# A change to a kernel

A Trainium2 kernel in raw Bass for eight cores. Each change is traced through the code before it is run; then its result is given, and at the end why.

## The inputs

From the reference program:

~~~python
kernel_name = 'mk_sandwich_d1_jaxref_1024_6b115f'
def setup_inputs(seed: int = 0):
    np.random.seed(seed)
    _w = jnp.asarray
    def _L0_attn_setup():
        import jax, jax.numpy as jnp
        import numpy as np
        N_HEADS = 16
        key = jax.random.key(seed)
        k_x, k_q, k_k, k_v, k_o = jax.random.split(key, 5)
        N, S, D = (8, 4096, 1024)
        scale = 0.02
        return {'x': jax.random.normal(k_x, (N, S, D), dtype=jnp.float32), 'Wq': jax.random.normal(k_q, (D, D), dtype=jnp.float32) * scale, 'Wk': jax.random.normal(k_k, (D, D), dtype=jnp.float32) * scale, 'Wv': jax.random.normal(k_v, (D, D), dtype=jnp.float32) * scale, 'Wo': jax.random.normal(k_o, (D, D), dtype=jnp.float32) * scale, 'bo': jnp.zeros((D,), dtype=jnp.float32)}
    _L0_attn_in = _L0_attn_setup()
    def _L0_ffn_setup():
        import jax, jax.numpy as jnp
        import numpy as np
        from jax import lax
        T, B, I, M, O = (256, 64, 1024, 1024, 1024)
        def _xavier(key, shape):
            fan_out, fan_in = shape
            limit = float(np.sqrt(6.0 / (fan_in + fan_out)))
            return jax.random.uniform(key, shape, jnp.float32, -limit, limit)
        key = jax.random.key(seed)
        ks = jax.random.split(key, 9)
        x = jax.random.normal(ks[0], (T, B, I), jnp.float32)
        return {'x': x, 'wf': _xavier(ks[1], (M, I)), 'uf': _xavier(ks[2], (M, M)), 'bf': jnp.zeros((M,), jnp.float32), 'wi': _xavier(ks[3], (M, I)), 'ui': _xavier(ks[4], (M, M)), 'bi': jnp.zeros((M,), jnp.float32), 'wc': _xavier(ks[5], (M, I)), 'uc': _xavier(ks[6], (M, M)), 'bc': jnp.zeros((M,), jnp.float32), 'wo': _xavier(ks[7], (O, I)), 'uo': _xavier(ks[8], (O, M)), 'bo': jnp.zeros((O,), jnp.float32), 'in_c': jnp.zeros((M,), jnp.float32)}
    _L0_ffn_in = _L0_ffn_setup()
    _d = {
        "L0_attn_x": _L0_attn_in["x"],
        "L0_attn_Wq": _L0_attn_in["Wq"],
        "L0_attn_Wk": _L0_attn_in["Wk"],
        "L0_attn_Wv": _L0_attn_in["Wv"],
        "L0_attn_Wo": _L0_attn_in["Wo"],
        "L0_attn_bo": _L0_attn_in["bo"],
        "L0_ffn_wf": _L0_ffn_in["wf"],
        "L0_ffn_uf": _L0_ffn_in["uf"],
        "L0_ffn_bf": _L0_ffn_in["bf"],
        "L0_ffn_wi": _L0_ffn_in["wi"],
        "L0_ffn_ui": _L0_ffn_in["ui"],
        "L0_ffn_bi": _L0_ffn_in["bi"],
        "L0_ffn_wc": _L0_ffn_in["wc"],
        "L0_ffn_uc": _L0_ffn_in["uc"],
        "L0_ffn_bc": _L0_ffn_in["bc"],
        "L0_ffn_wo": _L0_ffn_in["wo"],
        "L0_ffn_uo": _L0_ffn_in["uo"],
        "L0_ffn_bo": _L0_ffn_in["bo"],
        "L0_ffn_in_c": _L0_ffn_in["in_c"],
    }
    _x0 = _d["L0_attn_x"]
    _d["L0_attn_x"] = jax.random.normal(jax.random.fold_in(jax.random.key(seed), 1), (8, 4096, 1024), dtype=_x0.dtype)
    del _x0
    return _d
~~~

## The kernel

This version passes the check below. Parts that the changes do not touch are left out, as marked.

~~~python
import numpy as np
import ml_dtypes
import concourse.bass as bass
import concourse.mybir as mybir
from concourse.bass_utils import run_bass_kernel_spmd
F32 = mybir.dt.float32
BF16 = mybir.dt.bfloat16
AF = mybir.ActivationFunctionType
AL = mybir.AluOpType
AX = mybir.AxisListType.X
D = 1024
NB = 8
NT = 4
NCORES = 8
EPS = 1e-5
NG = 128
FW = ("wf", "uf", "wi", "ui", "wc", "uc", "wo2", "uo2")
def head_groups():
    return ([("V", 0, i // 2, i % 2) for i in range(8)]
            + [("K", 0, i // 2, i % 2) for i in range(8)]
            + [("Q", 0, i // 2, i % 2) for i in range(8)])
def slot_groups(G):
    if G >= NG:
        return {128: [("Z", 7, 2, 0), ("Z", 7, 2, 1)],
                130: [("Z", 7, 3, 0), ("Z", 7, 3, 1)]}.get(G, [])
    n, s = G // 16, G % 16
    out = []
    zt, zh = s // 4, s % 4
    if zh < 2:
        if zt < 2:
            if n > 0:
                out.append(("Z", n - 1, 2 + zt, zh))
        else:
            out.append(("Z", n, zt - 2, zh))
    if n < NB - 1:
        first = (s // 4) * 6 + (0, 1, 2, 4)[zh]
        for i in range(first, first + (1 if zh < 2 else 2)):
            if i < 8:
                out.append(("V", n + 1, i // 2, i % 2))
            elif i < 16:
                out.append(("K", n + 1, (i - 8) // 2, i % 2))
            else:
                out.append(("Q", n + 1, (i - 16) // 2, i % 2))
    return out
BIG = head_groups() + [k for G in range(NG + 3) for k in slot_groups(G)]
BN = {k: b for b, k in enumerate(BIG)}
ACT_CNT = []
DVE_CNT = []
# ... lines 49 to 51 left out
def hpos(hq):
    if hq < 16:
        return (hq // 4) * 4 + (hq + 2) % 4
    return hq
def hq_xw(v, half):
    return 4 * v + half if v < 4 else 16 + 2 * (v - 4) + half
def hq_cu(tt, half):
    return 4 * tt + 2 + half
def build():
    nc = bass.Bass("TRN2", target_bir_lowering=False)
    def din(name, shape, dt=F32):
        return nc.dram_tensor(name, shape, dt, kind="ExternalInput").ap()
    def dscr(name, shape, dt):
        return nc.dram_tensor(name, shape, dt, kind="Internal").ap()
    x_d = din("x", [32, 128, D])
    xr_d = din("xr", [32, 128, D])
    wq_d, wk_d, wv_d, wo_d = (din(n, [D, D]) for n in ("wqT", "wkT", "wvT", "woT"))
    bo_d = din("bo", [1, D])
    fw_d = [din(n + "T", [D, D]) for n in FW]
    bias_d = [din(n, [128, 8]) for n in ("bfv", "biv", "bcv", "incv")]
# ... lines 72 to 74 left out
    id_d = din("ident", [128, 128], BF16)
    out_d = nc.dram_tensor("out", [32, 128, D], F32, kind="ExternalOutput").ap()
    v_scr = dscr("v_scr", [32, 128, D], BF16)
# ... lines 78 to 81 left out
    BASE = 16512
    pos = [BASE]
    def region(size):
        o = pos[0]
        pos[0] += size
        assert pos[0] <= 229368
        return o
    def at(name, shape, dt, off):
        return nc.alloc_sbuf_tensor_at(name, shape, dt, offset=off)
    oWQ, oWK, oWV, oWO = (region(16384) for _ in range(4))
# ... lines 92 to 95 left out
    oVT = region(16384)
    oP = region(12288)
    oBO = region(4096)
    oXR = region(8192)
    oM = region(2048)
    wq, wk, wv, wo = (at(n, [128, 8192], BF16, o) for n, o in
                      (("wq", oWQ), ("wk", oWK), ("wv", oWV), ("wo", oWO)))
    qst = [at(f"qst{i}", [128, 8192], BF16, o) for i, o in enumerate((oQ0, oQ1))]
    kst = [at(f"kst{i}", [128, 8192], BF16, o) for i, o in enumerate((oK0, oK1))]
    xin = [at(f"xin{i}", [128, D], F32, oXZ + 4096 * i) for i in range(2)]
    zb = [at(f"zb{i}", [128, D], F32, oXZ + 8192 + 4096 * i) for i in range(2)]
    xln = [at(f"xln{i}", [128, D], BF16, oXLN + 2048 * i) for i in range(2)]
    xT = [at(f"xT{i}", [128, 4096], BF16, oXT + 8192 * i) for i in range(2)]
    vtok = [at(f"vtok{i}", [128, D], BF16, oVT + 2048 * i) for i in range(2)]
    vst = [at(f"vst{i}", [128, 16, 128], BF16, oVT + 4096 + 4096 * i) for i in range(3)]
    p32 = [at(f"p32_{i}", [128, 512], F32, oP + 2048 * i) for i in range(2)]
    pn = [at(f"pn{i}", [128, 512], BF16, oP + 4096 + 1024 * i) for i in range(2)]
    pt = [at(f"pt{i}", [128, 512], BF16, oP + 6144 + 1024 * i) for i in range(2)]
    zT = [at(f"zT{i}", [128, D], BF16, oP + 8192 + 2048 * i) for i in range(2)]
    bo_bc = at("bo_bc", [128, D], F32, oBO)
    xrb = [at(f"xrb{i}", [128, D], F32, oXR + 4096 * i) for i in range(2)]
    mo = [oM]
    def misc(name, shape, dt):
        n = shape[1] * (4 if dt is F32 else 2)
        o = mo[0]
        mo[0] += (n + 31) // 32 * 32
        assert mo[0] <= oM + 2048
        return at(name, shape, dt, o)
    ident = misc("ident_sb", [128, 128], BF16)
    bvec = [misc(f"bvec{i}", [128, 8], F32) for i in range(4)]
    hb = [misc(f"hb{i}", [128, 8], F32) for i in range(2)]
    c02 = misc("c02", [128, 8], F32)
    mhalf = misc("mhalf", [128, 1], F32)
    nm = [misc(f"nm{i}", [128, 4], F32) for i in range(2)]
    ls = [misc(f"ls{i}", [128, 4], F32) for i in range(2)]
    rl = [misc(f"rl{i}", [128, 4], F32) for i in range(2)]
    bst = [misc(f"bst{i}", [128, 12], F32) for i in range(2)]
    mv = [misc(f"mv{i}", [128, 2], F32) for i in range(2)]
    rs_ = [misc(f"rstd{i}", [128, 1], F32) for i in range(2)]
    bst1 = [misc(f"bst1_{i}", [128, 12], F32) for i in range(2)]
    mv1 = [misc(f"mv1_{i}", [128, 2], F32) for i in range(2)]
    rs1 = [misc(f"rstd1_{i}", [128, 1], F32) for i in range(2)]
    nmr1 = [misc(f"nmr1_{i}", [128, 1], F32) for i in range(2)]
    bst2 = [misc(f"bst2_{i}", [128, 12], F32) for i in range(2)]
    mv2 = [misc(f"mv2_{i}", [128, 2], F32) for i in range(2)]
    rs2 = [misc(f"rstd2_{i}", [128, 1], F32) for i in range(2)]
    fwt = [at(n, [128, 8192], BF16, o) for n, o in
           zip(FW, (oWV, oWK, oWQ, oQ0, oK0, oQ1, oK1, oXZ))]
    gat = [[at(f"{n}{i}", [128, 512], F32, oP + 6144 * i + 2048 * j)
            for j, n in enumerate(("tf", "ti", "tg"))] for i in range(2)]
    cst = at("cst", [128, 4096], F32, oWO)
    cbf = [at(f"cbf{i}", [128, 4096], BF16, oVT + 8192 * i) for i in range(2)]
    cu = [at(f"cu{i}", [128, D], F32, oWO + 4096 * i) for i in range(4)]
    hbuf = [at(f"hbuf{i}", [128, D], F32, oP + 4096 * i) for i in range(3)]
    h1 = [at(f"h1_{i}", [128, D], F32, (oQ0, oQ1, oK0)[i // 4] + 4096 * (i % 4))
          for i in range(12)]
    hx = {5: at("hx5", [128, 4096], BF16, oWV), 4: at("hx4", [128, 4096], BF16, oWV + 8192),
          3: at("hx3", [128, 4096], BF16, oWK), 2: at("hx2", [128, 4096], BF16, oWK + 8192),
          1: at("hx1", [128, 4096], BF16, oWQ), 0: at("hx0", [128, 4096], BF16, oWQ + 8192),
          7: xT[1], 6: xT[0]}
    def ps(name):
        return nc.alloc_psum_tensor(name, [128, 512], F32)
    big = [ps(f"ps_big{i}") for i in range(3)]
    psS = [ps(f"ps_s{i}") for i in range(2)]
    psO = [ps(f"ps_o{i}") for i in range(2)]
    psT = nc.alloc_psum_tensor("ps_t", [128, 1024], BF16)
    fbank = [big[0], big[1], big[2], psS[0]]
    hbank = [big[0], big[1], big[2], psS[0], psS[1], psO[0]]
    def sem(name):
        return nc.alloc_semaphore(name)
    d_x = [sem(f"d_x{i}") for i in range(2)]
    d_c = sem("d_c")
    d_w = {k: sem(f"d_w{k}") for k in "VKQZ"}
    d_vs = [sem(f"d_vs{i}") for i in range(2)]
    d_vl = [sem(f"d_vl{i}") for i in range(3)]
    d_zs = [sem(f"d_zs{i}") for i in range(2)]
    d_pre = [sem(f"d_pre{i}") for i in range(8)]
    d_fw = [sem(f"d_fw{i}") for i in range(8)]
    d_lz = [sem(f"d_lz{i}") for i in range(2)]
    d_x1 = [sem(f"d_x1_{i}") for i in range(2)]
    d_xs = [sem(f"d_xs{i}") for i in range(2)]
    d_b2 = sem("d_b2")
# ... lines 178 to 180 left out
    s_ms, s_cst = sem("s_ms"), sem("s_cst")
    s_bs, s_bn, s_rs, s_ap = sem("s_bs"), sem("s_bn"), sem("s_rs"), sem("s_ap")
    s_t1, s_t1e = sem("s_t1"), sem("s_t1e")
    s_big, e_act, e_dve = sem("s_big"), sem("e_act"), sem("e_dve")
    s_s, s_rm, s_exp, s_rc, s_nrm = (sem(n) for n in ("s_s", "s_rm", "s_exp", "s_rc", "s_nrm"))
    s_tr, s_pv, s_oe = sem("s_tr"), sem("s_pv"), sem("s_oe")
# ... lines 187 to 190 left out
    s_ve, p_ve1, p_ve2, h_ve = (sem(n) for n in ("s_ve", "p_ve1", "p_ve2", "h_ve"))
    s_mh = sem("s_mh")
    s_f, g_ev, s_A, s_B, s_S, s_cb = (sem(n) for n in ("s_f", "g_ev", "s_A", "s_B", "s_S", "s_cb"))
    s_h, h_ev, h_th, h_bs, h_bn = (sem(n) for n in ("s_h", "h_ev", "h_th", "h_bs", "h_bn"))
    h_r, h_m, h_ap, h_po = (sem(n) for n in ("h_r", "h_m", "h_ap", "h_po"))
    ZLAST = {u: BN[("Z", u // 4, u % 4, 1)] for u in range(32)}
    def tensor(t):
        def group(key):
            kind, n, i, half = key
            b = BN[key]
            bank = big[b % 3]
            if b >= 3:
                if BIG[b - 3][0] != "Z":
                    t.wait_ge(e_act, ACT_CNT[b - 3])
                if BIG[b - 3][0] != "V":
                    t.wait_ge(e_dve, DVE_CNT[b - 3])
            if kind == "V":
                if half == 0:
                    t.wait_ge(s_t1e, n * 4 + i + 1)
                    if n == 0 and i == 0:
                        t.wait_ge(d_w["V"], 16)
                for ft in range(8):
                    mm = t.matmul(bank[:], xT[n % 2][:, ft * 512 + i * 128:ft * 512 + (i + 1) * 128],
                                  wv[:, ft * D + half * 512:ft * D + half * 512 + 512],
                                  start=ft == 0, stop=ft == 7)
            elif kind in "KQ":
                w = wk if kind == "K" else wq
                if i == 0:
                    t.wait_ge(s_t1e, n * 4 + 2 * half + 2)
                    if n == 0 and half == 0:
                        t.wait_ge(d_w[kind], 16)
                for e in range(2):
                    c = 2 * i + e
                    for ft in range(8):
                        mm = t.matmul(bank[:, e * 256:(e + 1) * 256],
                                      w[:, ft * D + c * 128:ft * D + (c + 1) * 128],
                                      xT[n % 2][:, ft * 512 + half * 256:ft * 512 + half * 256 + 256],
                                      start=ft == 0, stop=ft == 7)
            else:
                u = n * 4 + i
                if half == 0:
                    t.wait_ge(s_oe, 2 * u + 2)
                    if u == 0:
                        t.wait_ge(d_w["Z"], 16)
                for ft in range(8):
                    mm = t.matmul(bank[:], zT[u % 2][:, ft * 128:(ft + 1) * 128],
                                  wo[:, ft * D + half * 512:ft * D + half * 512 + 512],
                                  start=ft == 0, stop=ft == 7)
            mm.then_inc(s_big, 1)
        def scores(G):
            n = G // 16
            if G % 16 == 0:
                t.wait_ge(e_act, ACT_CNT[BN[("Q", n, 3, 1)]])
                t.wait_ge(e_dve, DVE_CNT[BN[("Q", n, 3, 1)]])
            if G == 0:
                t.wait_ge(d_c, 16 * 10)
            if G >= 2:
                t.wait_ge(s_exp, G - 1)
            tt, uu = (G % 16) // 4, G % 4
            for par in range(2):
                for e in range(2):
                    pk = par * 2 + e
                    base = (tt * 128 + par * 64 + (2 * uu + e) * 8) * 16
                    mm = t.matmul(psS[G % 2][:, pk * 128:(pk + 1) * 128],
                                  qst[n % 2][0:72, base:base + 128],
# ... lines 256 to 258 left out
        def values(G):
# ... lines 260 to 262 left out
            if uu == 0:
                t.wait_ge(d_vl[u % 3], 32 * (u // 3 + 1))
            if G % 2 == 0 and k >= 2:
                t.wait_ge(s_oe, k - 1)
            for e in range(2):
# ... lines 268 to 270 left out
                                  vst[u % 3][:, par * 8 + a, :],
                                  pt[G % 2][:, (par * 2 + e) * 128:(par * 2 + e + 1) * 128],
                                  start=par == 0, stop=par == 1)
            mm.then_inc(s_pv, 1)
        def flip1(u):
            t.wait_ge(s_ap, u + 1)
            if u >= 1:
                t.wait_ge(s_t1e, u)
            if u == 0:
                t.wait_ge(d_c, 16 * 10)
            for ft in range(8):
                mm = t.transpose(psT[:, ft * 128:(ft + 1) * 128],
                                 xln[u % 2][:, ft * 128:(ft + 1) * 128], ident[:])
            mm.then_inc(s_t1, 1)
        def flip2(u):
            t.wait_ge(p_ap, u + 1)
            if u >= 1:
                t.wait_ge(p_t2e, u)
            else:
                t.wait_ge(s_t1e, 32)
            for ft in range(8):
                mm = t.transpose(psT[:, ft * 128:(ft + 1) * 128],
                                 xln[u % 2][:, ft * 128:(ft + 1) * 128], ident[:])
            mm.then_inc(p_t2, 1)
        for u in range(4):
            flip1(u)
        for i, key in enumerate(head_groups()):
            group(key)
            if i in (1, 3, 5, 7):
                flip1(4 + i // 2)
        for G in range(NG + 3):
            n, s = G // 16, G % 16
            gs = slot_groups(G)
            if len(gs) > 0:
                group(gs[0])
            if G < NG:
                scores(G)
            if len(gs) > 1:
                group(gs[1])
            if 2 <= G < NG + 2:
                values(G - 2)
            if G < NG and s % 4 == 3:
                if n < 6:
                    flip1((n + 2) * 4 + s // 4)
                elif n == 6:
                    flip2(s // 4)
# ... lines 317 to 356 left out
        def h_free(hq):
            if hq < 4:
                t.wait_ge(g_ev, 189 + hq)
            elif hq >= 6:
                t.wait_ge(h_ev, hpos(hq - 6) + 1)
# ... lines 362 to 387 left out
                                  start=m2 == 0, stop=m2 == 7)
                mm.then_inc(s_h, 1)
        for v in range(32):
            xw(v)
            if v < 4:
                cuo(v)
    def vector(v):
        def stats1(u):
            r = u % 2
            v.wait_ge(d_x[r], 16 * (u // 2 + 1))
            v.bn_stats(bst[r][:, 0:6], xin[r][:, 0:512])
            v.bn_stats(bst[r][:, 6:12], xin[r][:, 512:1024]).then_inc(s_bs, 1)
            v.wait_ge(s_bs, u + 1)
            v.bn_aggr(mv[r][:], bst[r][:]).then_inc(s_bn, 1)
        def apply1(u):
            r = u % 2
            v.wait_ge(s_rs, u + 1)
            if u >= 2:
                v.wait_ge(s_t1, u - 1)
            v.tensor_scalar(xln[r][:], xin[r][:], mv[r][:, 0:1], rs_[r][:],
                            AL.subtract, AL.mult).then_inc(s_ap, 1)
        def flip1_out(u):
            n, tt = u // 4, u % 4
            v.wait_ge(s_t1, u + 1)
            dst = xT[n % 2][:].rearrange("p (f t) -> p f t", f=8)[:, :, tt * 128:(tt + 1) * 128]
            v.tensor_copy(dst, psT[:].rearrange("p (f t) -> p f t", f=8)).then_inc(s_t1e, 1)
        def evict(key):
            kind, n, i, half = key
            b = BN[key]
            bank = big[b % 3]
            if kind == "V":
                return
            v.wait_ge(s_big, b + 1)
            if kind == "Z":
                u = n * 4 + i
                if half == 0 and u >= 2:
                    v.wait_ge(d_zs[u % 2], 16 * (u // 2))
                if u == 0:
                    v.wait_ge(d_c, 16 * 10)
                c = slice(half * 512, half * 512 + 512)
                v.tensor_tensor(zb[u % 2][:, c], bank[:], bo_bc[:, c],
                                AL.add).then_inc(e_dve, 1)
            else:
                st = kst if kind == "K" else qst
                dst = st[n % 2][0:64, :].rearrange("p (t h) -> p t h", h=16)[
                    :, half * 256:(half + 1) * 256, 8 + 2 * i:10 + 2 * i]
                src = bank[64:128, :].rearrange("p (c t) -> p t c", c=2)
                if kind == "K":
                    v.tensor_copy(dst, src).then_inc(e_dve, 1)
                else:
                    v.tensor_scalar(dst, src, 0.125, None, AL.mult).then_inc(e_dve, 1)
        def recip(G):
            v.wait_ge(s_exp, G + 1)
            v.reciprocal(rl[G % 2][:], ls[G % 2][:]).then_inc(s_rc, 1)
        def rowmax(G):
            v.wait_ge(s_s, G + 1)
            v.reduce_max(nm[G % 2][:], psS[G % 2][:].rearrange("p (k c) -> p k c", k=4),
                         axis=AX, negate=True).then_inc(s_rm, 1)
        def ptrans(G):
            v.wait_ge(s_nrm, G + 1)
            if G >= 2:
                v.wait_ge(s_pv, G - 1)
            v.transpose(pt[G % 2][:], pn[G % 2][:]).then_inc(s_tr, 1)
        def post_stats(u):
            r = u % 2
            v.wait_ge(d_lz[r], 32 * (u // 2 + 1))
            v.bn_stats(bst1[r][:, 0:6], xin[r][:, 0:512])
            v.bn_stats(bst1[r][:, 6:12], xin[r][:, 512:1024]).then_inc(p_bs1, 1)
            v.wait_ge(p_bs1, u + 1)
            v.bn_aggr(mv1[r][:], bst1[r][:]).then_inc(p_bn1, 1)
        def post_x1(u):
            r = u % 2
            v.wait_ge(p_n1, u + 1)
            v.tensor_tensor(xrb[r][:], xrb[r][:], xin[r][:], AL.add).then_inc(p_x1, 1)
            v.wait_ge(p_x1, u + 1)
            v.bn_stats(bst2[r][:, 0:6], xrb[r][:, 0:512])
            v.bn_stats(bst2[r][:, 6:12], xrb[r][:, 512:1024]).then_inc(p_bs2, 1)
            v.wait_ge(p_bs2, u + 1)
            v.bn_aggr(mv2[r][:], bst2[r][:]).then_inc(p_bn2, 1)
        def post_apply(u):
            r = u % 2
            v.wait_ge(p_r2, u + 1)
            if u >= 2:
                v.wait_ge(p_t2, u - 1)
            else:
                v.wait_ge(s_t1, 31 + u)
            v.tensor_scalar(xln[r][:], xrb[r][:], mv2[r][:, 0:1], rs2[r][:],
                            AL.subtract, AL.mult).then_inc(p_ap, 1)
        def flip2_out(u):
            n, tt = u // 4, u % 4
            v.wait_ge(p_t2, u + 1)
            if tt == 0 and n >= 2:
                v.wait_ge(d_xs[n % 2], 16 * (n // 2))
            dst = xT[n % 2][:].rearrange("p (f t) -> p f t", f=8)[:, :, tt * 128:(tt + 1) * 128]
            v.tensor_copy(dst, psT[:].rearrange("p (f t) -> p f t", f=8)).then_inc(p_t2e, 1)
        stats1(0)
        for u in range(8):
            if u < 7:
                stats1(u + 1)
            apply1(u)
            if u >= 1:
                flip1_out(u - 1)
        flip1_out(7)
        v.wait_ge(d_c, 16 * 10)
        v.tensor_scalar(hb[0][:], bvec[0][:], 0.5, None, AL.mult)
        v.tensor_scalar(hb[1][:], bvec[1][:], 0.5, None, AL.mult)
        v.tensor_scalar(c02[:], bvec[3][:], 2.0, None, AL.mult).then_inc(s_cst, 1)
        for key in head_groups():
            evict(key)
        for G in range(NG + 3):
            n, s = G // 16, G % 16
            gs = slot_groups(G)
            if 1 <= G <= NG:
                recip(G - 1)
            if len(gs) > 0:
                evict(gs[0])
            if G < NG:
                rowmax(G)
            if 1 <= G <= NG:
                ptrans(G - 1)
            if len(gs) > 1:
                evict(gs[1])
            if G < NG:
                tt = s // 4
                if n < 6:
                    u = (n + 2) * 4 + tt
                    if s % 4 == 0:
                        if u > 8:
                            flip1_out(u - 1)
                        stats1(u)
                    elif s % 4 == 2:
# ... lines 519 to 534 left out
        v.tensor_copy(cbf[0][:].rearrange("p (m t) -> p m t", m=8),
                      bvec[3][:].unsqueeze(2).to_broadcast([128, 8, 512])).then_inc(s_c0, 1)
        for n in range(NB):
            for k in range(24):
                if k % 3 == 2:
# ... lines 540 to 542 left out
                    S_ = cst[:, mt * 512:(mt + 1) * 512]
# ... lines 544 to 571 left out
        def h_add(w):
            for half in range(2):
                hq = hq_xw(w, half)
                c = slice(half * 512, half * 512 + 512)
                v.wait_ge(s_h, hq + 1)
                if half == 0 and w >= 3:
                    v.wait_ge(h_po, w - 2)
                v.tensor_tensor(hbuf[w % 3][:, c], hbank[hq % 6][:], cu[w % 4][:, c],
                                AL.add).then_inc(h_ev, 1)
        def h_stats(w):
            r = w % 2
            v.wait_ge(h_th, w + 1)
            v.bn_stats(bst[r][:, 0:6], hbuf[w % 3][:, 0:512])
            v.bn_stats(bst[r][:, 6:12], hbuf[w % 3][:, 512:1024]).then_inc(h_bs, 1)
            v.wait_ge(h_bs, w + 1)
            v.bn_aggr(mv[r][:], bst[r][:]).then_inc(h_bn, 1)
        v.wait_ge(s_cb, 64)
        v.wait_ge(d_b2, 16)
        for w in range(32):
            if w < 4:
                for half in range(2):
                    hq = hq_cu(w, half)
                    c = slice(half * 512, half * 512 + 512)
                    v.wait_ge(s_h, hq + 1)
                    v.tensor_tensor(cu[w][:, c], hbank[hq % 6][:], bo_bc[:, c],
                                    AL.add).then_inc(h_ev, 1)
                v.wait_ge(h_ev, 4 * w + 2)
# ... lines 599 to 602 left out
    def scalar(a):
        def evict(key):
            kind, n, i, half = key
            b = BN[key]
            bank = big[b % 3]
            if kind == "Z":
                return
            a.wait_ge(s_big, b + 1)
            if kind == "V":
                u = n * 4 + i
                if half == 0 and u >= 2:
                    a.wait_ge(d_vs[u % 2], 16 * (u // 2))
                a.copy(vtok[u % 2][:, half * 512:half * 512 + 512], bank[:]).then_inc(e_act, 1)
            else:
                st = kst if kind == "K" else qst
                dst = st[n % 2][0:64, :].rearrange("p (t h) -> p t h", h=16)[
                    :, half * 256:(half + 1) * 256, 2 * i:2 * i + 2]
                a.activation(dst, bank[0:64, :].rearrange("p (c t) -> p t c", c=2), AF.Copy,
                             scale=1.0 if kind == "K" else 0.125).then_inc(e_act, 1)
        def exps(G):
            a.wait_ge(s_rm, G + 1)
            if G >= 2:
                a.wait_ge(s_nrm, G - 1)
            for pk in range(4):
                c = slice(pk * 128, (pk + 1) * 128)
                ex = a.activation(p32[G % 2][:, c], psS[G % 2][:, c], AF.Exp,
                                  bias=nm[G % 2][:, pk:pk + 1],
                                  accum_out=ls[G % 2][:, pk:pk + 1])
            ex.then_inc(s_exp, 1)
        def oevict(k):
            u, half = k // 2, k % 2
            a.wait_ge(s_pv, 2 * k + 2)
            if half == 0 and u >= 2:
                a.wait_ge(s_big, ZLAST[u - 2] + 1)
            dst = zT[u % 2][:].rearrange("p (t a q) -> p a t q", t=8, a=8)[:, half * 4:half * 4 + 4]
            a.copy(dst, psO[k % 2][:].rearrange("p (a t q) -> p a t q", a=4, t=8)).then_inc(s_oe, 1)
        def post_norm(u):
            r = u % 2
            a.wait_ge(p_m1, u + 1)
            a.activation(xin[r][:], xin[r][:], AF.Identity, bias=nmr1[r][:],
                         scale=rs1[r][:]).then_inc(p_n1, 1)
        for key in head_groups():
            evict(key)
        for G in range(NG + 3):
            n, s = G // 16, G % 16
            gs = slot_groups(G)
            if len(gs) > 0:
                evict(gs[0])
            if G < NG:
                exps(G)
            if len(gs) > 1:
                evict(gs[1])
            if n == 6 and G < NG and s % 4 == 0:
                post_norm(s // 4)
            if 2 <= G < NG + 2 and G % 2 == 1:
                oevict((G - 2) // 2)
        a.wait_ge(s_cst, 1)
        for n in range(NB):
            for k in range(24):
# ... lines 662 to 670 left out
                if gi < 2:
                    a.activation(gat[i % 2][gi][:], fbank[q % 4][:], AF.Tanh,
                                 bias=hb[gi][:, mt:mt + 1], scale=0.5).then_inc(g_ev, 1)
                else:
                    a.activation(gat[i % 2][2][:], fbank[q % 4][:], AF.Tanh,
                                 bias=bvec[2][:, mt:mt + 1]).then_inc(g_ev, 1)
                if n < NB - 1 and k % 5 == 1 and k < 20:
                    post_norm((n + 1) * 4 + k // 5)
        def h_apply(w):
            a.wait_ge(h_m, w + 1)
            a.activation(hbuf[w % 3][:], hbuf[w % 3][:], AF.Identity, bias=nmr1[w % 2][:],
                         scale=rs1[w % 2][:]).then_inc(h_ap, 1)
        for w in range(32):
            a.wait_ge(h_ev, hpos(hq_xw(w, 1)) + 1)
            a.activation(hbuf[w % 3][:], hbuf[w % 3][:], AF.Tanh).then_inc(h_th, 1)
            if w >= 1:
                h_apply(w - 1)
        h_apply(31)
    def gpsimd(g):
        for kind, dst, src in (("V", wv, wv_d), ("K", wk, wk_d), ("Q", wq, wq_d), ("Z", wo, wo_d)):
            g.dma_start(out=dst[:].rearrange("p (f m) -> p f m", f=8),
                        in_=src.rearrange("(f p) m -> p f m", p=128)).then_inc(d_w[kind], 16)
        g.memset(mhalf[:], -0.5).then_inc(s_mh, 1)
        g.wait_ge(s_mh, 1)
        for i in range(3):
            mem = g.memset(vst[i][:], 0.0)
        mem.then_inc(s_ms, 1)
        def rstd1(u):
            r = u % 2
            g.wait_ge(s_bn, u + 1)
            if u >= 2:
                g.wait_ge(s_ap, u - 1)
            g.tensor_scalar(rs_[r][:], mv[r][:, 1:2], EPS, None, AL.add).then_inc(s_ve, 1)
            g.wait_ge(s_ve, u + 1)
            g.tensor_tensor(rs_[r][:], rs_[r][:], mhalf[:], AL.pow).then_inc(s_rs, 1)
        def normp(G):
            g.wait_ge(s_rc, G + 1)
            if G >= 2:
                g.wait_ge(s_tr, G - 1)
            for pk in range(4):
                c = slice(pk * 128, (pk + 1) * 128)
                op = g.tensor_scalar(pn[G % 2][:, c], p32[G % 2][:, c], rl[G % 2][:, pk:pk + 1],
                                     1.0, AL.mult, AL.mult)
            op.then_inc(s_nrm, 1)
        def post_r1(u):
            r = u % 2
            g.wait_ge(p_bn1, u + 1)
            g.tensor_scalar(rs1[r][:], mv1[r][:, 1:2], EPS, None, AL.add).then_inc(p_ve1, 1)
            g.wait_ge(p_ve1, u + 1)
            g.tensor_tensor(rs1[r][:], rs1[r][:], mhalf[:], AL.pow).then_inc(p_r1, 1)
            g.wait_ge(p_r1, u + 1)
            g.tensor_scalar(nmr1[r][:], mv1[r][:, 0:1], rs1[r][:], -1.0,
                            AL.mult, AL.mult).then_inc(p_m1, 1)
        def post_r2(u):
            r = u % 2
            g.wait_ge(p_bn2, u + 1)
            g.tensor_scalar(rs2[r][:], mv2[r][:, 1:2], EPS, None, AL.add).then_inc(p_ve2, 1)
            g.wait_ge(p_ve2, u + 1)
            g.tensor_tensor(rs2[r][:], rs2[r][:], mhalf[:], AL.pow).then_inc(p_r2, 1)
        def precast(i):
            w, q = i // 4, i % 4
            g.dma_start(out=fw_scr[w].rearrange("p (f m) -> p f m", f=8)[:, 2 * q:2 * q + 2, :],
                        in_=fw_d[w].rearrange("(f p) m -> p f m", p=128)[:, 2 * q:2 * q + 2, :]
                        ).then_inc(d_pre[w], 16)
        for u in range(8):
            rstd1(u)
        for G in range(NG + 3):
# ... lines 738 to 754 left out
        def h_rstd(w):
            r = w % 2
            g.wait_ge(h_bn, w + 1)
            if w >= 2:
                g.wait_ge(h_ap, w - 1)
            g.tensor_scalar(rs1[r][:], mv[r][:, 1:2], EPS, None, AL.add).then_inc(h_ve, 1)
            g.wait_ge(h_ve, w + 1)
            g.tensor_tensor(rs1[r][:], rs1[r][:], mhalf[:], AL.pow).then_inc(h_r, 1)
            g.wait_ge(h_r, w + 1)
            g.tensor_scalar(nmr1[r][:], mv[r][:, 0:1], rs1[r][:], -1.0,
                            AL.mult, AL.mult).then_inc(h_m, 1)
        def h_out(w):
            g.wait_ge(h_ap, w + 1)
            g.wait_ge(d_h1[w % 12], 16 * (w // 12 + 1))
            g.tensor_tensor(h1[w % 12][:], h1[w % 12][:], hbuf[w % 3][:], AL.add).then_inc(h_po, 1)
        for w in range(32):
            h_rstd(w)
            if w >= 1:
                h_out(w - 1)
        h_out(31)
    def sync(s):
        def xload(u):
            if u >= 2:
                s.wait_ge(s_ap, u - 1)
            s.dma_start(out=xin[u % 2][:], in_=x_d[u]).then_inc(d_x[u % 2], 16)
        def vstore(u):
            s.wait_ge(e_act, ACT_CNT[BN[("V", u // 4, u % 4, 1)]])
            s.dma_start(out=v_scr[u], in_=vtok[u % 2][:]).then_inc(d_vs[u % 2], 16)
        def vload(u):
            s.wait_ge(d_vs[u % 2], 16 * (u // 2 + 1))
            if u < 3:
                s.wait_ge(s_ms, 1)
            else:
                s.wait_ge(s_pv, 4 * (u - 3) + 4)
            for par in range(2):
                src = bass.AP(tensor=v_scr.tensor, offset=u * 131072 + par * 65536,
                              ap=[[64, 128], [8192, 8], [1, 64]])
                s.dma_start(out=vst[u % 3][:, par * 8:par * 8 + 8, par * 64:par * 64 + 64],
                            in_=src).then_inc(d_vl[u % 3], 16)
        def zstore(u):
            s.wait_ge(e_dve, DVE_CNT[ZLAST[u]])
            s.dma_start(out=z_scr[u], in_=zb[u % 2][:]).then_inc(d_zs[u % 2], 16)
        def fload(w):
            s.wait_ge(d_pre[w], 64)
            s.dma_start(out=fwt[w][:], in_=fw_scr[w]).then_inc(d_fw[w], 16)
        def post_load(u):
            r = u % 2
            s.wait_ge(d_zs[r], 16 * (u // 2 + 1))
            if u < 2:
                s.wait_ge(s_ap, 32)
            else:
                s.wait_ge(p_x1, u - 1)
            s.dma_start(out=xin[r][:], in_=z_scr[u]).then_inc(d_lz[r], 16)
            if u >= 2:
                s.wait_ge(d_x1[r], 16 * (u // 2))
                s.wait_ge(p_ap, u - 1)
            s.dma_start(out=xrb[r][:], in_=xr_d[u]).then_inc(d_lz[r], 16)
        def post_store(u):
            s.wait_ge(p_x1, u + 1)
            s.dma_start(out=x1_scr[u], in_=xrb[u % 2][:]).then_inc(d_x1[u % 2], 16)
        def xs_store(n):
            s.wait_ge(p_t2e, 4 * n + 4)
            s.dma_start(out=xs_scr[n], in_=xT[n % 2][:]).then_inc(d_xs[n % 2], 16)
        xload(0)
        xload(1)
        s.dma_start(out=ident[:], in_=id_d).then_inc(d_c, 16)
        for i in range(2):
            s.dma_start(out=qst[i][64:72, :], in_=mq_d).then_inc(d_c, 16)
            s.dma_start(out=kst[i][64:72, :], in_=mk_d).then_inc(d_c, 16)
        for i in range(4):
            s.dma_start(out=bvec[i][:], in_=bias_d[i]).then_inc(d_c, 16)
        s.dma_start(out=bo_bc[:], in_=bass.AP(tensor=bo_d.tensor, offset=0,
                                              ap=[[0, 128], [1, D]])).then_inc(d_c, 16)
        for u in range(2, 10):
            xload(u)
        for u in range(4):
            vstore(u)
            if u < 3:
                vload(u)
        for G in range(NG + 3):
            n, sl = G // 16, G % 16
            if G < NG:
                if n < 6 and sl % 4 == 2 and (n + 2) * 4 + sl // 4 + 2 < 32:
                    xload((n + 2) * 4 + sl // 4 + 2)
                if n < 7 and sl in (1, 2, 3, 5):
                    vstore((n + 1) * 4 + (1, 2, 3, 5).index(sl))
                if (G + 6) % 4 == 0 and 3 <= (G + 6) // 4 < 32:
                    vload((G + 6) // 4)
            for key in slot_groups(G):
                if key[0] == "Z" and key[3] == 1:
                    zstore(key[1] * 4 + key[2])
            if n == 6:
                if sl == 0:
                    post_load(0)
                    post_load(1)
                elif sl % 4 == 1:
                    post_store(sl // 4)
                elif sl % 4 == 3 and sl // 4 < 2:
                    post_load(sl // 4 + 2)
                if sl == 6:
# ... lines 855 to 871 left out
        s.dma_start(out=bo_bc[:], in_=bass.AP(tensor=bo2_d.tensor, offset=0,
                                              ap=[[0, 128], [1, D]])).then_inc(d_b2, 16)
        for n in range(NB - 1):
            for tt in range(4):
# ... lines 876 to 888 left out
        def h1_load(w):
            n, tt = 7 - w // 4, w % 4
            if w >= 12:
                s.wait_ge(d_ho[w % 12], 16 * (w // 12))
            else:
                s.wait_ge(d_x1[(n * 4 + tt) % 2], 16 * 16)
            s.dma_start(out=h1[w % 12][:], in_=x1_scr[n * 4 + tt]).then_inc(d_h1[w % 12], 16)
        def hx_load(n):
            s.wait_ge(d_xs[n % 2], 16 * 3)
            s.dma_start(out=hx[n][:], in_=xs_scr[n]).then_inc(d_hx[n], 16)
# ... lines 899 to 926 left out
_CACHE = {}
HEADS = np.concatenate([np.arange(0, 16, 2), np.arange(1, 16, 2)])
def _rows_for_core(j):
    tt, a, q = np.meshgrid(np.arange(4), np.arange(8), HEADS, indexing="ij")
    return (256 * q + 32 * j + 8 * tt + a).reshape(-1)
def kernel(L0_attn_x, L0_attn_Wq, L0_attn_Wk, L0_attn_Wv, L0_attn_Wo,
# ... lines 933 to 937 left out
    TT = lambda a: np.ascontiguousarray(np.asarray(a, f32).T)
# ... lines 939 to 969 left out
~~~

## The check

Each version is built for the chip and then run in the instruction-level simulator with its race detector on. The run must end, and the outputs must be finite and agree with the reference within bounds. A version can fail by a data race, a semaphore race, a deadlock, NaN or inf, wrong values, a read of memory that it has not written, or a refusal by the build. The simulator fills memory that was never written with NaN and refuses most reads of bytes that still belong to an earlier tile.

## Change 1, to the kernel above

~~~diff
--- before.py
+++ after.py
@@ -16,7 +16,7 @@
 NG = 128
 FW = ("wf", "uf", "wi", "ui", "wc", "uc", "wo2", "uo2")
 def head_groups():
-    return ([("V", 0, i // 2, i % 2) for i in range(8)]
+    return ([("V", 0, i % 4, i // 4) for i in range(8)]
             + [("K", 0, i // 2, i % 2) for i in range(8)]
             + [("Q", 0, i // 2, i % 2) for i in range(8)])
 def slot_groups(G):
@@ -108,6 +108,8 @@
     xT = [at(f"xT{i}", [128, 4096], BF16, oXT + 8192 * i) for i in range(2)]
     vtok = [at(f"vtok{i}", [128, D], BF16, oVT + 2048 * i) for i in range(2)]
     vst = [at(f"vst{i}", [128, 16, 128], BF16, oVT + 4096 + 4096 * i) for i in range(3)]
+    vhead = [at(f"vhead{i}", [128, D], BF16, oP + 2048 * i) for i in range(4)]
+    xhead = [xin[0], xin[1], zb[0], zb[1]]
     p32 = [at(f"p32_{i}", [128, 512], F32, oP + 2048 * i) for i in range(2)]
     pn = [at(f"pn{i}", [128, 512], BF16, oP + 4096 + 1024 * i) for i in range(2)]
     pt = [at(f"pt{i}", [128, 512], BF16, oP + 6144 + 1024 * i) for i in range(2)]
@@ -126,6 +128,7 @@
     hb = [misc(f"hb{i}", [128, 8], F32) for i in range(2)]
     c02 = misc("c02", [128, 8], F32)
     mhalf = misc("mhalf", [128, 1], F32)
+    junk = misc("junk", [128, 1], F32)
     nm = [misc(f"nm{i}", [128, 4], F32) for i in range(2)]
     ls = [misc(f"ls{i}", [128, 4], F32) for i in range(2)]
     rl = [misc(f"rl{i}", [128, 4], F32) for i in range(2)]
@@ -165,7 +168,10 @@
         return nc.alloc_semaphore(name)
     d_x = [sem(f"d_x{i}") for i in range(2)]
     d_c = sem("d_c")
-    d_w = {k: sem(f"d_w{k}") for k in "VKQZ"}
+    d_xh = [sem(f"d_xh{i}") for i in range(4)]
+    d_vh = sem("d_vh")
+    d_id, d_b = sem("d_id"), sem("d_b")
+    d_w = {k: sem(f"d_w{k}") for k in ("V0", "V1", "K0", "K1", "Q0", "Q1", "Z")}
     d_vs = [sem(f"d_vs{i}") for i in range(2)]
     d_vl = [sem(f"d_vl{i}") for i in range(3)]
     d_zs = [sem(f"d_zs{i}") for i in range(2)]
@@ -207,8 +213,8 @@
             if kind == "V":
                 if half == 0:
                     t.wait_ge(s_t1e, n * 4 + i + 1)
-                    if n == 0 and i == 0:
-                        t.wait_ge(d_w["V"], 16)
+                if n == 0 and i == 0:
+                    t.wait_ge(d_w[f"V{half}"], 16)
                 for ft in range(8):
                     mm = t.matmul(bank[:], xT[n % 2][:, ft * 512 + i * 128:ft * 512 + (i + 1) * 128],
                                   wv[:, ft * D + half * 512:ft * D + half * 512 + 512],
@@ -217,8 +223,8 @@
                 w = wk if kind == "K" else wq
                 if i == 0:
                     t.wait_ge(s_t1e, n * 4 + 2 * half + 2)
-                    if n == 0 and half == 0:
-                        t.wait_ge(d_w[kind], 16)
+                if n == 0 and half == 0 and i % 2 == 0:
+                    t.wait_ge(d_w[f"{kind}{i // 2}"], 16)
                 for e in range(2):
                     c = 2 * i + e
                     for ft in range(8):
@@ -243,7 +249,7 @@
                 t.wait_ge(e_act, ACT_CNT[BN[("Q", n, 3, 1)]])
                 t.wait_ge(e_dve, DVE_CNT[BN[("Q", n, 3, 1)]])
             if G == 0:
-                t.wait_ge(d_c, 16 * 10)
+                t.wait_ge(d_c, 16 * 4)
             if G >= 2:
                 t.wait_ge(s_exp, G - 1)
             tt, uu = (G % 16) // 4, G % 4
@@ -277,7 +283,7 @@
             if u >= 1:
                 t.wait_ge(s_t1e, u)
             if u == 0:
-                t.wait_ge(d_c, 16 * 10)
+                t.wait_ge(d_id, 16)
             for ft in range(8):
                 mm = t.transpose(psT[:, ft * 128:(ft + 1) * 128],
                                  xln[u % 2][:, ft * 128:(ft + 1) * 128], ident[:])
@@ -296,8 +302,8 @@
             flip1(u)
         for i, key in enumerate(head_groups()):
             group(key)
-            if i in (1, 3, 5, 7):
-                flip1(4 + i // 2)
+            if i in (12, 14, 17, 19):
+                flip1(4 + (12, 14, 17, 19).index(i))
         for G in range(NG + 3):
             n, s = G // 16, G % 16
             gs = slot_groups(G)
@@ -394,9 +400,13 @@
     def vector(v):
         def stats1(u):
             r = u % 2
-            v.wait_ge(d_x[r], 16 * (u // 2 + 1))
-            v.bn_stats(bst[r][:, 0:6], xin[r][:, 0:512])
-            v.bn_stats(bst[r][:, 6:12], xin[r][:, 512:1024]).then_inc(s_bs, 1)
+            xi = xhead[u % 4] if u < 8 else xin[r]
+            if u < 8:
+                v.wait_ge(d_xh[u % 4], 16 * (u // 4 + 1))
+            else:
+                v.wait_ge(d_x[r], 16 * (u // 2 - 3))
+            v.bn_stats(bst[r][:, 0:6], xi[:, 0:512])
+            v.bn_stats(bst[r][:, 6:12], xi[:, 512:1024]).then_inc(s_bs, 1)
             v.wait_ge(s_bs, u + 1)
             v.bn_aggr(mv[r][:], bst[r][:]).then_inc(s_bn, 1)
         def apply1(u):
@@ -404,7 +414,8 @@
             v.wait_ge(s_rs, u + 1)
             if u >= 2:
                 v.wait_ge(s_t1, u - 1)
-            v.tensor_scalar(xln[r][:], xin[r][:], mv[r][:, 0:1], rs_[r][:],
+            xi = xhead[u % 4] if u < 8 else xin[r]
+            v.tensor_scalar(xln[r][:], xi[:], mv[r][:, 0:1], rs_[r][:],
                             AL.subtract, AL.mult).then_inc(s_ap, 1)
         def flip1_out(u):
             n, tt = u // 4, u % 4
@@ -423,7 +434,7 @@
                 if half == 0 and u >= 2:
                     v.wait_ge(d_zs[u % 2], 16 * (u // 2))
                 if u == 0:
-                    v.wait_ge(d_c, 16 * 10)
+                    v.wait_ge(d_b, 16 * 5)
                 c = slice(half * 512, half * 512 + 512)
                 v.tensor_tensor(zb[u % 2][:, c], bank[:], bo_bc[:, c],
                                 AL.add).then_inc(e_dve, 1)
@@ -481,19 +492,24 @@
             dst = xT[n % 2][:].rearrange("p (f t) -> p f t", f=8)[:, :, tt * 128:(tt + 1) * 128]
             v.tensor_copy(dst, psT[:].rearrange("p (f t) -> p f t", f=8)).then_inc(p_t2e, 1)
         stats1(0)
-        for u in range(8):
-            if u < 7:
+        for u in range(4):
+            if u < 3:
                 stats1(u + 1)
             apply1(u)
             if u >= 1:
                 flip1_out(u - 1)
-        flip1_out(7)
-        v.wait_ge(d_c, 16 * 10)
+        flip1_out(3)
+        for i, key in enumerate(head_groups()):
+            evict(key)
+            if i in (9, 11, 13, 15):
+                stats1(4 + (i - 9) // 2)
+                apply1(4 + (i - 9) // 2)
+            if i in (12, 14, 17, 19):
+                flip1_out(4 + (12, 14, 17, 19).index(i))
+        v.wait_ge(d_b, 16 * 5)
         v.tensor_scalar(hb[0][:], bvec[0][:], 0.5, None, AL.mult)
         v.tensor_scalar(hb[1][:], bvec[1][:], 0.5, None, AL.mult)
         v.tensor_scalar(c02[:], bvec[3][:], 2.0, None, AL.mult).then_inc(s_cst, 1)
-        for key in head_groups():
-            evict(key)
         for G in range(NG + 3):
             n, s = G // 16, G % 16
             gs = slot_groups(G)
@@ -610,9 +626,10 @@
             a.wait_ge(s_big, b + 1)
             if kind == "V":
                 u = n * 4 + i
-                if half == 0 and u >= 2:
-                    a.wait_ge(d_vs[u % 2], 16 * (u // 2))
-                a.copy(vtok[u % 2][:, half * 512:half * 512 + 512], bank[:]).then_inc(e_act, 1)
+                if half == 0 and u >= 6:
+                    a.wait_ge(d_vs[u % 2], 16 * (u // 2 - 2))
+                vt = vhead[u] if u < 4 else vtok[u % 2]
+                a.copy(vt[:, half * 512:half * 512 + 512], bank[:]).then_inc(e_act, 1)
             else:
                 st = kst if kind == "K" else qst
                 dst = st[n % 2][0:64, :].rearrange("p (t h) -> p t h", h=16)[
@@ -621,6 +638,8 @@
                              scale=1.0 if kind == "K" else 0.125).then_inc(e_act, 1)
         def exps(G):
             a.wait_ge(s_rm, G + 1)
+            if G == 0:
+                a.wait_ge(d_vh, 16 * 4)
             if G >= 2:
                 a.wait_ge(s_nrm, G - 1)
             for pk in range(4):
@@ -641,6 +660,8 @@
             a.wait_ge(p_m1, u + 1)
             a.activation(xin[r][:], xin[r][:], AF.Identity, bias=nmr1[r][:],
                          scale=rs1[r][:]).then_inc(p_n1, 1)
+        a.wait_ge(s_mh, 1)
+        a.activation(junk[:], mhalf[:], AF.Exp)
         for key in head_groups():
             evict(key)
         for G in range(NG + 3):
@@ -687,9 +708,13 @@
                 h_apply(w - 1)
         h_apply(31)
     def gpsimd(g):
-        for kind, dst, src in (("V", wv, wv_d), ("K", wk, wk_d), ("Q", wq, wq_d), ("Z", wo, wo_d)):
-            g.dma_start(out=dst[:].rearrange("p (f m) -> p f m", f=8),
-                        in_=src.rearrange("(f p) m -> p f m", p=128)).then_inc(d_w[kind], 16)
+        for kind, dst, src in (("V", wv, wv_d), ("K", wk, wk_d), ("Q", wq, wq_d)):
+            for c in range(2):
+                g.dma_start(out=dst[:].rearrange("p (f m) -> p f m", f=8)[:, :, c * 512:c * 512 + 512],
+                            in_=src.rearrange("(f p) m -> p f m", p=128)[:, :, c * 512:c * 512 + 512]
+                            ).then_inc(d_w[f"{kind}{c}"], 16)
+        g.dma_start(out=wo[:].rearrange("p (f m) -> p f m", f=8),
+                    in_=wo_d.rearrange("(f p) m -> p f m", p=128)).then_inc(d_w["Z"], 16)
         g.memset(mhalf[:], -0.5).then_inc(s_mh, 1)
         g.wait_ge(s_mh, 1)
         for i in range(3):
@@ -774,14 +799,23 @@
         h_out(31)
     def sync(s):
         def xload(u):
-            if u >= 2:
-                s.wait_ge(s_ap, u - 1)
+            s.wait_ge(s_ap, u - 1)
             s.dma_start(out=xin[u % 2][:], in_=x_d[u]).then_inc(d_x[u % 2], 16)
+        def xload_head(u):
+            if u >= 4:
+                s.wait_ge(s_ap, u - 3)
+            s.dma_start(out=xhead[u % 4][:], in_=x_d[u]).then_inc(d_xh[u % 4], 16)
         def vstore(u):
             s.wait_ge(e_act, ACT_CNT[BN[("V", u // 4, u % 4, 1)]])
-            s.dma_start(out=v_scr[u], in_=vtok[u % 2][:]).then_inc(d_vs[u % 2], 16)
+            if u < 4:
+                s.dma_start(out=v_scr[u], in_=vhead[u][:]).then_inc(d_vh, 16)
+            else:
+                s.dma_start(out=v_scr[u], in_=vtok[u % 2][:]).then_inc(d_vs[u % 2], 16)
         def vload(u):
-            s.wait_ge(d_vs[u % 2], 16 * (u // 2 + 1))
+            if u < 4:
+                s.wait_ge(d_vh, 16 * 4)
+            else:
+                s.wait_ge(d_vs[u % 2], 16 * (u // 2 - 1))
             if u < 3:
                 s.wait_ge(s_ms, 1)
             else:
@@ -815,22 +849,22 @@
         def xs_store(n):
             s.wait_ge(p_t2e, 4 * n + 4)
             s.dma_start(out=xs_scr[n], in_=xT[n % 2][:]).then_inc(d_xs[n % 2], 16)
-        xload(0)
-        xload(1)
-        s.dma_start(out=ident[:], in_=id_d).then_inc(d_c, 16)
+        s.dma_start(out=ident[:], in_=id_d).then_inc(d_id, 16)
+        for u in range(8):
+            xload_head(u)
         for i in range(2):
             s.dma_start(out=qst[i][64:72, :], in_=mq_d).then_inc(d_c, 16)
             s.dma_start(out=kst[i][64:72, :], in_=mk_d).then_inc(d_c, 16)
-        for i in range(4):
-            s.dma_start(out=bvec[i][:], in_=bias_d[i]).then_inc(d_c, 16)
-        s.dma_start(out=bo_bc[:], in_=bass.AP(tensor=bo_d.tensor, offset=0,
-                                              ap=[[0, 128], [1, D]])).then_inc(d_c, 16)
-        for u in range(2, 10):
-            xload(u)
         for u in range(4):
             vstore(u)
-            if u < 3:
-                vload(u)
+        for u in range(3):
+            vload(u)
+        for i in range(4):
+            s.dma_start(out=bvec[i][:], in_=bias_d[i]).then_inc(d_b, 16)
+        s.dma_start(out=bo_bc[:], in_=bass.AP(tensor=bo_d.tensor, offset=0,
+                                              ap=[[0, 128], [1, D]])).then_inc(d_b, 16)
+        for u in range(8, 10):
+            xload(u)
         for G in range(NG + 3):
             n, sl = G // 16, G % 16
             if G < NG:
~~~

### Trace

1. Hunks, in order.
   - `head_groups`: the V keys become (i%4, i//4).
   - New `vhead[0..3]` at oP+2048·i; `xhead` aliases `xin` and `zb`; new `junk` in the misc region.
   - New semaphores `d_xh` (4), `d_vh`, `d_id`, `d_b`; `d_w` grows from 4 to 7.
   - Tensor: per-half weight waits; `d_c` at 64; `d_id` for `flip1(0)`; flips 4..7 after head groups 12, 14, 17, 19.
   - Vector: `stats1`/`apply1` read `xhead` for u<8; `d_b` waits; evictions interleaved with units 4..7.
   - Scalar: V evictions into `vhead`; a `d_vh` wait in `exps(0)`; a dummy Exp.
   - Gpsimd: weight DMAs in column halves.
   - Sync: `xload_head`, new store/load counts, new issue order.

2. Group order. BIG positions 0..3 are V(0,0..3,0) and 4..7 are V(0,0..3,1). Tensor, scalar and vector all loop over `head_groups()`, so they share the order. Group b=3 waits for `ACT_CNT[0]`, as bank 0 needs. The lines filling the count lists are left out; the printed uses index them by BIG position. V(0,i,0) waits for `s_t1e` i+1; the half-1 keys follow later on the same queue, with `s_t1e` already at 4.

3. Weights. Does each half's wait cover the columns read? V half 0 reads `ft*D+0..511` behind V0; b=4 has i=0, half=1 and waits for V1. K reads c=2i+e: i=0,1 give columns 0..511 (K0), and i=2,3 give 512..1023 (K1). Waits fall at i=0 and i=2 with half 0, which precede half 1 in the order. Q is the same, and Z keeps one DMA. Each semaphore has one DMA and a wait of 16. The cast from F32 to BF16 stays on gpsimd, where the Trainium skill places casting DMAs. Covered.

4. Input tiles. `xload_head(0..3)` fill xin0, xin1, zb0, zb1, each `d_xh` reaching 16. `xload_head(4)` waits for `s_ap`≥1 before refilling xin0; u=7 waits for `s_ap`≥4. `stats1(4)` waits for 32, `stats1(3)` for 16. A second load follows an apply whose stats had waited for the first, so no two DMAs share a counter in flight. `xload(8)` waits for `s_ap`≥7 and xin0's last head reader is apply 4; `xload(9)` waits for 8 and xin1's is apply 5. `stats1(8)` waits `16*(4-3)`=16, `stats1(10)` 32, `stats1(31)` 16·12=192; loads 9, 11, ..., 31 number 12. Exact.

5. Can a Z eviction into `zb` overtake a head load or read? zb0's last load is u=6, which vector waits for in `stats1(6)`, and `apply1(6)` follows on vector. The first Z eviction is vector's own, at G=8. Vector has by then waited for `s_t1e`-related work through `flip1_out(6)`, whose `s_t1`≥7 follows `s_ap`≥7, so the read has completed.

6. Head interleave, by hand. Vector: after evict 9, stats/apply 4; after 11, unit 5; after 12, `flip1_out(4)`; after 13, unit 6; after 14, `flip1_out(5)`; after 15, unit 7; after 17 and 19, flips out 6 and 7. Tensor: flips 4, 5, 6, 7 after groups 12, 14, 17, 19.
   - `apply1(4)` needs `s_t1`≥3, present from the initial flips.
   - `flip1(4)` needs `s_ap`≥5 and `s_t1e`≥4; both precede vector's evict 12.
   - `apply1(6)`, after evict 13, needs `s_t1`≥5 from `flip1(4)`, issued before group 13.
   - `flip1(5)`, after group 14, needs `s_t1e`≥5, given after evict 12, and `s_ap`≥6.
   - `apply1(7)` needs `s_t1`≥6, from the flip after group 14. `flip1(6)` needs `s_ap`≥7 and `s_t1e`≥6, the latter after evict 14.
   - `flip1(7)` needs `s_ap`≥8 and `s_t1e`≥7, the latter after evict 17.

   Is any bank wait circular? Group 15 needs evict 12, before `flip1_out(4)`; group 16 needs 13, before `apply1(6)`; group 18 needs 15. Each is free of later tensor work. No cycle. Gpsimd's `rstd1(0..7)` needs only `s_bn` and `s_ap` in that order.

7. Reuse of `mv`, `rs_`, `psT`. `bn_aggr` for u=4 overwrites mv0 after `apply1(2)`, whose `s_rs`≥3 implies gpsimd's read finished. Vector has also taken `s_t1`≥4 in `flip1_out(3)`, so the applies before it are complete. `rs_` is guarded by `s_ap`≥u-1. psT is written only after `s_t1e`≥u and read after `s_t1`≥u+1, which keeps PE and DVE apart in the bank. xT1 is first used by n=1 groups, which wait for `s_t1e`≥5 at G=0.

8. `vhead` covers oP..oP+8192, exactly p32, pn and pt; zT starts at oP+8192. Does the next owner wait for the stores? p32 is written by `exps(0)` after `a.wait_ge(d_vh, 16 * 4)`, the full total of four stores. pn needs `s_rc`≥1, from `s_exp`≥1, behind that wait; pt needs `s_nrm`≥1. Tile 1 follows on the same engines. All three owners are ordered.

9. V counts. Stores 0..3 wait for the half-1 key's ACT count, which includes half 0. `vload(0..3)` wait for `d_vh`≥64. Store 4 is the first on `d_vs[0]`; `vload(4)` waits `16*(2-1)`=16, `vload(31)` 16·14=224, and stores 5, 7, ..., 31 number 14. Eviction u=6 waits for 16 (store 4), u=7 for 16 (store 5), u=31 for 16·13=208, through store 29. Evictions 4 and 5 use fresh vtok tiles, so dropping the old u≥2 wait costs nothing.

10. Constants. `d_c` has four mask DMAs, total 64, waited in `scores(0)`. `d_b` has four biases and `bo_bc`, total 80, waited by vector before `hb` and all Z evictions. Scalar's `bvec[2]` reads lie behind `s_cst`. ident has its own 16. Sync issues `d_b` after `vload(2)`, needing only V evictions and `s_ms`; vector blocks on `d_b` only after its head, so no cycle. `xload(8)` and `xload(9)` need applies 6 and 7, which come before that too.

11. Dummy Exp. It reads mhalf behind `s_mh`≥1, the memset's increment, and is finite; junk is never read. The [128,1] operands are legal on ScalarE. Misc bytes: 256+128+64+32+32+32 (junk) = 544; nm, ls, rl 192 → 736; bst, mv, rstd 256 → 992; set 1 320 → 1312; set 2 256 → 1568, under 2048. Ten more semaphores join roughly 120, below the 256 on the core, of which some are reserved.

12. Left-out lines of gpsimd, sync, scalar and scores could name an altered semaphore; no printed use does. No fault was found. The riskiest new access is `vhead` under p32/pn/pt, closed by `a.wait_ge(d_vh, 16 * 4)`; next is the interleaved flip chain, closed by step 6's counts. The forecast is a pass.

Verdict before the run: it passes the check (chance of passing: 91 in 100).

### Result

The version passed the check. It also gave the right result on a Trainium2 chip.

## Why change 1 passed

A near version deadlocked:

~~~text
DeadlockException: Deadlock detected!
simulate(): machine quiescent with 5 timeline(s) still parked — deadlock:
  Core 0: DVE waits for PE, PE waits for DVE.
  Core 0: DVE is stuck at I-9810 (EventSemaphore, just before kernel.py:417): s_t1 (Sem183) is 4 and must be >= 5. PE I-467 (Matmult, kernel.py:287) would add 1, but comes 27 instructions after I-440, where PE is stuck; 27 more instructions would add to it.
  Core 0: PE is stuck at I-440 (EventSemaphore, just before kernel.py:230): e_dve (Sem187) is 6 and must be >= 7. DVE I-9813 (TensorCopy, kernel.py:446) would add 1, but comes 3 instructions after I-9810, where DVE is stuck; 185 more instructions would add to it.
[cut]
~~~

From that version to this one:

~~~diff
--- before.py
+++ after.py
@@ -129,4 +129,5 @@
     c02 = misc("c02", [128, 8], F32)
     mhalf = misc("mhalf", [128, 1], F32)
+    junk = misc("junk", [128, 1], F32)
     nm = [misc(f"nm{i}", [128, 4], F32) for i in range(2)]
     ls = [misc(f"ls{i}", [128, 4], F32) for i in range(2)]
@@ -302,6 +303,6 @@
         for i, key in enumerate(head_groups()):
             group(key)
-            if key[0] == "Q" and i % 2 == 1:
-                flip1(4 + (i - 16) // 2)
+            if i in (12, 14, 17, 19):
+                flip1(4 + (12, 14, 17, 19).index(i))
         for G in range(NG + 3):
             n, s = G // 16, G % 16
@@ -501,10 +502,9 @@
         for i, key in enumerate(head_groups()):
             evict(key)
-            if key[0] == "K" and i % 2 == 1:
-                stats1(4 + (i - 8) // 2)
-                apply1(4 + (i - 8) // 2)
-            if key[0] == "Q" and i % 2 == 0 and i > 16:
-                flip1_out(3 + (i - 16) // 2)
-        flip1_out(7)
+            if i in (9, 11, 13, 15):
+                stats1(4 + (i - 9) // 2)
+                apply1(4 + (i - 9) // 2)
+            if i in (12, 14, 17, 19):
+                flip1_out(4 + (12, 14, 17, 19).index(i))
         v.wait_ge(d_b, 16 * 5)
         v.tensor_scalar(hb[0][:], bvec[0][:], 0.5, None, AL.mult)
@@ -662,5 +662,5 @@
                          scale=rs1[r][:]).then_inc(p_n1, 1)
         a.wait_ge(s_mh, 1)
-        a.activation(rl[0][:, 0:1], mhalf[:], AF.Exp)
+        a.activation(junk[:], mhalf[:], AF.Exp)
         for key in head_groups():
             evict(key)
~~~

The tightest place is the split of units 4 to 7 over the head. `apply1(u)` waits on `s_t1` for `u - 1`, so vector's `apply1(6)`, placed after evict 13, needs `s_t1` 5, which only `flip1(4)` gives. Tensor must issue that flip before a group whose bank wait needs an eviction behind `apply1(6)`.

The tensor line `if i in (12, 14, 17, 19):` does this. `flip1(4)` follows group 12 and needs only `s_ap` 5 (after evict 9) and `s_t1e` 4. `flip1(5)` follows group 14 and needs `s_t1e` 5. Vector's matching list gives that with `flip1_out(4)` after evict 12.

The near version placed `flip1(4)` after group 17 and `flip1_out(4)` after evict 18. Group 17 reuses the bank of key 14 and needs evict 14, the seventh `e_dve`. Vector had done evicts 8 to 13, six increments, and stood in `apply1(6)`. The message says exactly this: `s_t1` is 4 and must be at least 5; `e_dve` is 6 and must be at least 7; each increment comes after the other engine's stuck wait.

The deciding rule is in the code's waits and queue order, and the message confirms it.

The trace in hindsight. The forecast was right. Step 6 decided it: it has `apply1(6)` needing `s_t1` 5 from `flip1(4)` before group 13, and `apply1(7)` needing 6 from the flip after group 14. Its bank list names groups 15, 16 and 18 but not 17, the near version's stuck one. Group 17 needs evict 14, behind `apply1(6)`, which `flip1(4)` already serves.

Step 10 is false in "needing only V evictions and `s_ms`": sync also passes `s_ap` up to 4 in `xload_head(7)` and `d_vh` 64 in `vload`. None of these needs work that lies behind vector's `d_b` wait, so no cycle follows.

Recounting gives 1568 misc bytes and ten added semaphores, as stated. Steps 2, 11 and 12 touch left-out lines or an estimated total; the pass settles those doubts for this version.

To carry over. When producer and consumer work is interleaved into two engines' queues that also share rotating banks, check for each inserted wait that its producer is issued before the first bank wait needing an eviction behind that inserted wait.
